# A change to a kernel

A Trainium2 kernel in raw Bass. Each change is traced through the code before it is run; then its result is given, and at the end why.

## The inputs

From the reference program:

~~~python
kernel_name = 'mk_conv_seq_d2_conv_nhwc64_0f0246'
~~~

The reference program's inputs, by name, type and shape:

~~~text
x: float32 [8, 256, 256, 64]
L0_conv_qkv_w: float32 [192, 64]
L0_conv_qkv_b: float32 [192]
L0_conv_proj_w: float32 [64, 64]
L0_conv_proj_b: float32 [64]
L0_conv_logit_scale: float32 [4, 1, 1]
L0_conv_cpb_w1: float32 [512, 2]
L0_conv_cpb_b1: float32 [512]
L0_conv_cpb_w2: float32 [4, 512]
L0_conv_norm1_g: float32 [64]
L0_conv_norm1_b: float32 [64]
L0_conv_norm2_g: float32 [64]
L0_conv_norm2_b: float32 [64]
L0_conv_fc1_w: float32 [256, 64]
L0_conv_fc1_b: float32 [256]
L0_conv_fc2_w: float32 [64, 256]
L0_conv_fc2_b: float32 [64]
L1_conv_w_real: float32 [64, 128, 128]
L1_conv_w_imag: float32 [64, 128, 128]
~~~

## The kernel

This version passes the check below. Parts that the changes do not touch are left out, as marked.

~~~python
from collections import namedtuple
from contextlib import ExitStack
import numpy as np
import concourse.bass as bass
from concourse import mybir
F32 = mybir.dt.float32
ALU = mybir.AluOpType
ACT = mybir.ActivationFunctionType
AX = mybir.AxisListType
P = 128
C = 64
HEADS, HD = 4, 16
WIN = 4
N = WIN * WIN
HID = 256
ROWS = 16
# ... lines 17 to 24 stand in the diff
MODES = 128
T = 256
# ... lines 27 to 29 left out
Group = namedtuple("Group", "base off")
# ... lines 31 to 63 left out
def swin_then_fourier(nc, x, qkv_wt, qkv_b, v_b, proj_wt, proj_b, logit_scale, cpb_w1t, cpb_b1, cpb_w2t,
                      n1g, n1b, n2g, n2b, fc1_wt, fc1_b, fc2_wt, fc2_b, w_real, w_imag,
                      coords, pick, parity, mean, dft, inverse, average, out, y, mix):
    B, H, W, _ = x.shape
    NS = B * H // ROWS
    G = NS * GPS
    BL1, NCH = out.shape[0], C
    HALF = W // 2
    xr = x.rearrange("b h w c -> (b h) w c")
    yr = y.rearrange("b h c w -> (b h) c w")
    with ExitStack() as ctx:
        def sb(name, cols):
            return ctx.enter_context(nc.sbuf_tensor(name, [P, cols], F32))
        def sem(name):
            return ctx.enter_context(nc.semaphore(name))
        ps = ctx.enter_context(nc.psum_tensor("ps", [P, 8, 512], F32))
        arena = sb("arena", 2 * T * C)
        used = [0]
        def carve(cols):
            a = used[0]
            used[0] += cols
            assert used[0] <= 2 * T * C
            return arena[:, a:a + cols]
        ident, ones = carve(P), carve(P)
        wqkv, bqkv = carve(3 * C), carve(3 * C)
        w1 = carve(HID)
        b1 = carve(2)
        w2 = carve(2 * C).rearrange("p (k n) -> p k n", k=2)
        wp = carve(C)
        wpe = carve(2 * C).rearrange("p (e n) -> p e n", e=2)
        wpb = carve(P)
# ... lines 95 to 101 stand in the diff
        relt = [carve(2 * N).rearrange("p (q m) -> p q m", q=2) for _ in range(2)]
        picks = carve(N * P).rearrange("p (m q) -> p m q", m=N)
        cw1, cco = carve(512), carve(RELS)
        cb1 = carve(4)
        cw2 = carve(4 * HEADS).rearrange("p (k h) -> p k h", k=4)
# ... lines 107 to 158 stand in the diff
        xT_sb, squared, logged, rooted, exped, oT_sb = (
            sem(n) for n in ("xT_sb", "squared", "logged", "rooted", "exped", "oT_sb"))
# ... lines 161 to 175 stand in the diff
        m_out = [sem(f"m_out{i}") for i in range(NB)]
        ch_in = [sem(f"ch_in{i}") for i in range(NB)]
        o_ps, o_act, o_dve, rows_out = sem("o_ps"), sem("o_act"), sem("o_dve"), sem("rows_out")
        def there(g):
            return not isinstance(g.base, int) or 0 <= g.base + g.off < G
        def need(eng, s, g, per=1):
            if there(g):
                assert isinstance(g.base, int) or PEEL + g.off >= 0
                eng.wait_ge(s, g.base * per + (g.off + 1) * per)
        def need_norms(eng, s, g, h):
            if there(g) or there(h):
                eng.wait_ge(s, h.base + (h.off + 3))
        def after(eng, *users):
            for s, g in users:
                if there(g):
                    need(eng, s, g)
                    return
        def settled(eng):
            eng.sem_inc(passed, 1)
        def before(g, n=1):
            return Group(g.base, g.off - n)
        def ring(g, n):
            return (g.off + (g.base if isinstance(g.base, int) else 0)) % n
# ... lines 199 to 206 left out
        def ago(s, k):
            return [Group(s, k - d) for d in range(LAG + 2)]
# ... lines 209 to 211 left out
        def _(sp):
# ... lines 213 to 258 left out
                for j in range(2):
                    mix_store(c2 - 1, j)
# ... lines 261 to 297 stand in the diff
                sp.wait_ge(m_out[j], 16 * (NCH // 2))
            def channel_in(b, cq, j, before):
                if before is not None:
# ... lines 301 to 307 stand in the diff
                    channel_in(b, 0, j, b * NCH + j + 1 - NB if b else None)
                with sp.Fori(1, NCH // NB) as cq:
                    for j in range(NB):
                        channel_in(b, cq, j, cq * NB + (b * NCH + j + 1 - NB))
        @block.tensor
        def _(pe):
            mm = pe.matmul
# ... lines 315 to 319 left out
            for k in range(4):
                ins = mm(tr[0:RELS, 0:HEADS], hid[:, k, :], cw2[:, k, :], start=(k == 0), stop=(k == 3))
            ins.then_inc(made, 1)
            pe.wait_ge(set_up, 8)
            for m in range(N):
                ins = mm(acc[:, 0:N * HEADS].rearrange("p (m h) -> p m h", h=HEADS)[:, m, :], picks[0:RELS, m, :],
                         table[0:RELS, :], start=True, stop=True)
            ins.then_inc(made, 1)
            pe.wait_ge(wts, 8)
# ... lines 329 to 334 stand in the diff
                    pe.wait_ge(v_sb, c2 * 2 + (j - 1))
                mm(mmb[j], wri[j][:, 0:P], dftm[:, 0:512], start=True, stop=False)
                mm(mmb[j], wri[j][:, P:2 * P], dftm[:, 512:1024], start=False, stop=True).then_inc(v_ps, 1)
            def mix_step2(c2, j, first):
# ... lines 339 to 341 left out
                for k in range(2):
                    for r in range(2):
                        ins = mm(ps[:, j, k * T:(k + 1) * T], vri[j][:, r * T + k * P:r * T + (k + 1) * P],
# ... lines 345 to 350 left out
            with pe.Fori(1, NCH // 2) as c2:
                for j in range(2):
                    mix_step(c2, j, False)
                for j in range(2):
# ... lines 355 to 441 stand in the diff
                                b = 1 - a
                                ins = mm(V1[b * C:b * C + C, :], ones[a * C:a * C + C, a * C:a * C + C],
                                         sq1x[a * C:a * C + C, :], start=True, stop=True, tile_position=(a * C, b * C))
                        if there(h):
                            for a in range(2):
                                ins = mm(V2[a * C:a * C + C, :], ones[a * C:a * C + C, a * C:a * C + C],
                                         sq2[a * C:a * C + C, :], start=True, stop=True, tile_position=(a * C, a * C))
                        ins.then_inc(var_ps, 1)
                def first_layer(g, kk, M, done):
# ... lines 451 to 461 stand in the diff
                    if there(g):
                        if kk == 0:
                            need(pe, gelu0, g)
                            need(pe, dn2_sb, before(g))
                        else:
                            need(pe, gelu1, g)
                        for a in range(2):
# ... lines 469 to 487 stand in the diff
                    pe.wait_ge(o_dve if j % 2 else o_act, cq * (NB // 2) + (b * (NCH // 2) + j // 2 + 1 - NB // 2))
                for k in range(2):
                    for r in range(2):
                        ins = mm(ps[:, j, k * T:(k + 1) * T], amat[j][:, r * T + k * P:r * T + (k + 1) * P],
# ... lines 492 to 500 left out
        def _(act):
# ... lines 502 to 513 left out
                mix_step(0, j, True)
            with act.Fori(1, NCH // 2) as c2:
# ... lines 516 to 534 stand in the diff
                        f(lss, ssc[ring(g, 2)], ACT.Ln, scale=LNUP).then_inc(logged, 1)
                def root_norm(g):
# ... lines 537 to 542 left out
                def exponent(g):
                    if there(g):
                        need(act, shifted, g)
# ... lines 546 to 555 stand in the diff
                        need(act, sq1x_in, before(g), 32)
                        f(sq1, D1, ACT.Square, bias=be1).then_inc(sq1_sb, 1)
# ... lines 558 to 564 stand in the diff
                        need_norms(act, var_ps, g, h)
                        k = slice(0 if there(g) else 1, 2 if there(h) else 1)
                        f(l12[:, k, :], VV[:, k, :], ACT.Ln, bias=eps).then_inc(l12_sb, 1)
                def root_norms(g, h):
                    if there(g) or there(h):
# ... lines 570 to 573 left out
                        f(r12[:, k, :], l12[:, k, :], ACT.Exp, scale=-0.5).then_inc(r12_sb, 1)
                def gelu(g, kk, M, ready, free, done):
                    if there(g):
# ... lines 577 to 595 stand in the diff
                act.wait_ge(o_ps, cq * NB + (b * NCH + j + 1))
                f(orow[:, :, :, bass.ds(cq * NB + j, 1)].rearrange("p k n c -> p (k n) c"),
                  ps[:, j, :].unsqueeze(2), ACT.Copy).then_inc(o_act, 1)
# ... lines 599 to 615 left out
        def _(dve):
# ... lines 617 to 648 left out
            for e in range(2):
                tt(relb[:, :, :, e], relt[0], relt[1], ALU.add).then_inc(set_up, 1)
            ts(scale, scale, float(np.float32(np.log(100.0))), None, ALU.min).then_inc(set_up, 1)
            dve.wait_ge(made, 7)
# ... lines 653 to 658 stand in the diff
                dve.wait_ge(m_ps, c2 * 2 + j + 1)
                if not first:
# ... lines 661 to 663 left out
                mix_step(0, j, True)
            with dve.Fori(1, NCH // 2) as c2:
# ... lines 666 to 681 stand in the diff
                        dve.tensor_reduce(ss, sq.rearrange("p (n d) -> p n d", d=HD), AX.X, ALU.add).then_inc(summed, 1)
                def clamp(g):
                    if there(g):
                        need(dve, summed, g)
                        need(dve, logged, before(g, 2))
                        ts(ssc[ring(g, 2)], ss, 1e-24, None, ALU.max).then_inc(clamped, 1)
                def turn_k(g):
# ... lines 689 to 695 stand in the diff
                        need(dve, S_ps, before(g))
                        dve.transpose(qT.rearrange("p s q n -> p (s q n)"), qe).then_inc(qT_sb, 1)
# ... lines 698 to 705 stand in the diff
                        need(dve, biased, g)
                        need(dve, shifted, before(g))
                        dve.tensor_reduce(mx.rearrange("p (n e) -> p n e", e=2), prob[ring(g, 2)].rearrange("p (n m e) -> p n e m", m=N, e=2), AX.X, ALU.max)\
                            .then_inc(maxed, 1)
                def sum_prob(g):
                    if there(g):
                        need(dve, exped, g)
                        dve.tensor_reduce(sm.rearrange("p (n e) -> p n e", e=2), prob[ring(g, 2)].rearrange("p (n m e) -> p n e m", m=N, e=2), AX.X, ALU.add)\
                            .then_inc(prob_sum, 1)
                def invert(g):
                    if there(g):
                        need(dve, prob_sum, g)
                        need(dve, probs, before(g))
                        dve.reciprocal(rs, sm).then_inc(prob_rec, 1)
# ... lines 720 to 765 stand in the diff
                                ps[:, j, :].unsqueeze(2)).then_inc(o_dve, 1)
            for i in range(2):
# ... lines 768 to 775 left out
        def _(pool):
            tt = pool.tensor_tensor
            pool.memset(ident, 0.0).then_inc(made_id, 1)
            pool.wait_ge(made_id, 1)
# ... lines 780 to 804 stand in the diff
                        need(pool, rooted, g)
                        r = rn[ring(g, 2)][:, 0]
                        tt(r, r, scale.unsqueeze(1).to_broadcast([P, SLOTS, HEADS]), ALU.mult).then_inc(scaled, 1)
                def norm_k(g):
                    if there(g):
# ... lines 810 to 816 stand in the diff
                    if there(g):
# ... lines 818 to 824 stand in the diff
                    if there(g):
                        need(pool, maxed, g)
                        pr = prob[ring(g, 2)].rearrange("p (n m e) -> p n m e", m=N, e=2)
                        tt(pr, pr, mx.rearrange("p (n e) -> p n e", e=2).unsqueeze(2).to_broadcast([P, N, N, 2]), ALU.subtract).then_inc(shifted, 1)
                def divide(g):
                    if there(g):
# ... lines 831 to 862 stand in the diff
    t = lambda n: np.ascontiguousarray(np.asarray(inputs[L0 + n]).T)
    row = lambda n: np.asarray(inputs[L0 + n]).reshape(1, -1)
# ... lines 865 to 890 left out
~~~

## The check

Each version is built for the chip and then run in the instruction-level simulator with its race detector on. The run must end, and the outputs must be finite and agree with the reference within bounds. A version can fail by a data race, a semaphore race, a deadlock, NaN or inf, wrong values, a read of memory that it has not written, or a refusal by the build. The simulator fills memory that was never written with NaN and refuses most reads of bytes that still belong to an earlier tile.

## Change 1, to the kernel above

~~~diff
--- before.py
+++ after.py
@@ -17,8 +17,7 @@
 QW = 32
 GPS = 4
 SLOTS = 8
-LAG = 7
-SWAP = 4
+LAG = 10
 PEEL = 16
 RELS = (2 * WIN - 1) ** 2
 KERNEL = 25
@@ -95,7 +94,9 @@
         bv, b2 = carve(HEADS), carve(HEADS)
         rsum = carve(8)
         par = carve(4)
-        g1, o1, g2, o2, be1, be2 = (carve(1) for _ in range(6))
+        offs = carve(4)
+        o1, o2, g1, g2 = (offs[:, i:i + 1] for i in range(4))
+        be1, be2, o12 = (carve(1) for _ in range(3))
         scale = carve(HEADS)
         eps, up = carve(1), carve(1)
         relb = carve(2 * 2 * N).rearrange("p (q m e) -> p q m e", q=2, e=2)
@@ -107,52 +108,54 @@
         hid = carve(4 * RELS).rearrange("p (k r) -> p k r", k=4)
         table = carve(HEADS)
         xin = carve(4 * P).rearrange("p (s n) -> p s n", s=4)
-        xT = carve(4 * P).rearrange("p (s n) -> p s n", s=4)
-        xTo = [carve(512) for _ in range(4)]
-        qkv = [carve(3 * 512).rearrange("p (w s n) -> p w s n", w=3, s=SLOTS) for _ in range(4)]
+        xT, xTc = carve(512), carve(512)
+        xr8 = [carve(512) for _ in range(8)]
+        qk = [carve(1024).rearrange("p (w s n) -> p w s n", w=2, s=SLOTS) for _ in range(2)]
+        vb = [carve(512) for _ in range(4)]
         sq = carve(1024)
         ss, ssc, lss = carve(C), [carve(C) for _ in range(2)], carve(C)
         rn = [carve(C).rearrange("p (w s h) -> p w s h", w=2, s=SLOTS) for _ in range(2)]
         kn = carve(512)
         qe = carve(1024)
-        kT = carve(512).rearrange("p (s q n) -> p s q n", s=SLOTS, q=2)
+        kT = carve(512)
         qT = carve(1024).rearrange("p (s q n) -> p s q n", s=SLOTS, q=2)
         prob = [carve(512) for _ in range(2)]
         mx, sm, rs = (carve(4 * SLOTS) for _ in range(3))
-        pT = carve(512).rearrange("p (s q h i) -> p s q h i", s=SLOTS, q=2, h=2)
+        pT = carve(512)
         vexp = carve(1024).rearrange("p (s h e d) -> p s h e d", s=SLOTS, h=HEADS, e=2)
-        oT = carve(512).rearrange("p (a s i) -> p a s i", a=2, i=N)
-        sq1, sq1x, sq2, x1T, dn2, yg = (carve(512) for _ in range(6))
+        oT = carve(512)
+        sq1, sq1x, sq2, dn2, yg = (carve(512) for _ in range(5))
+        x1T = [carve(512) for _ in range(4)]
         l12, r12 = (carve(1024).rearrange("p (k n) -> p k n", k=2) for _ in range(2))
-        x1o = [carve(512) for _ in range(4)]
         hT = [carve(1024).rearrange("p (a n) -> p a n", a=2) for _ in range(2)]
-        ystripe = [sb(f"ystripe{i}", ROWS * HALF)[:, :].rearrange("p (r q n) -> p r q n", r=ROWS, q=GPS)
+        ystripe = [sb(f"ystripe{i}", ROWS * HALF)[:, :].rearrange("p (r n) -> p r n", r=ROWS)
                    for i in range(2)]
         NB = 8
         dftm, invm, avgm = sb("dftm", 1024), sb("invm", 512), sb("avgm", 512)
         wri = [sb(f"wri{i}", 2 * P) for i in range(2)]
         vri = [sb(f"vri{i}", 512) for i in range(2)]
         amat = [sb(f"amat{i}", 512) for i in range(NB)]
-        xch = [sb(f"xch{i}", 512) for i in range(NB)]
+        rows = sb("rows", NB * 512)
+        xch = [rows[:, i * 512:(i + 1) * 512] for i in range(NB)]
+        kTx = rows[:, 0:2048].rearrange("p (c s q t) -> p c s q t", c=4, s=SLOTS, q=2)
+        pTx = rows[:, 2048:4096].rearrange("p (c q x h n) -> p c q x h n", c=4, q=2, x=SLOTS, h=2)
+        kTb = rows[:, 0:2048].rearrange("p (c n) -> p c n", c=4)
+        pTb = rows[:, 2048:4096].rearrange("p (c n) -> p c n", c=4)
         orow = arena[:, :].rearrange("p (k n c) -> p k n c", k=2, c=C)
         mmb = [ps[:, 4, :], ps[:, 5, :]]
         acc, tr = ps[:, 6, :], ps[:, 7, :]
         MA, MB = ps[:, 0:2, :], ps[:, 2:4, :]
-        PV = ps[:, 4:6, 0:256]
+        SB, PV = ps[:, 4, :], ps[:, 5, :]
         D1, H2 = ps[:, 6, :], ps[:, 7, :]
         VV = ps[:, 4:6, :]
         V1, V2 = VV[:, 0, :], VV[:, 1, :]
-        XT = MB[:, 0, :]
-        def S(sl):
-            return ps[:, 4 + sl // 4, 256:512]
-        def SC(sl):
-            return sl % 4 * 64
-        SR = ps[:, 4:6, 256:512].rearrange("p b (s n) -> p b s n", n=64)
+        XT = MB[:, :, 256:512]
         consts, made, set_up = sem("consts"), sem("made"), sem("set_up")
         made_id, wts = sem("made_id"), sem("wts")
         x_in, y_out = sem("x_in"), [sem("y_out0"), sem("y_out1")]
-        xT_ps, qkvA_ps, qkvB_ps, S_ps, pvA_ps, pvB_ps, proj_ps = (
-            sem(n + "_ps") for n in ("xT", "qkvA", "qkvB", "S", "pvA", "pvB", "proj"))
+        xT_ps, qk_ps, v_ps2, S_ps, pv_ps, proj_ps = (
+            sem(n + "_ps") for n in ("xT", "qk", "vproj", "S", "pv", "proj"))
+        xr_in, kTx_in, pTx_in, xTc_sb = sem("xr_in"), sem("kTx_in"), sem("pTx_in"), sem("xTc_sb")
         var_ps, fc1a_ps, fc1b_ps, fc2a_ps, fc2b_ps = (
             sem(n + "_ps") for n in ("var", "fc1a", "fc1b", "fc2a", "fc2b"))
         sq1x_in = sem("sq1x_in")
@@ -161,15 +164,15 @@
         sq1_sb, sq2_sb, l12_sb, r12_sb = (
             sem(n + "_sb") for n in ("sq1", "sq2", "l12", "r12"))
         gelu0, gelu1 = sem("gelu0"), sem("gelu1")
-        qkvA_sb, qkvB_sb, summed, clamped, kT_sb, qT_sb = (
-            sem(n) for n in ("qkvA_sb", "qkvB_sb", "summed", "clamped", "kT_sb", "qT_sb"))
+        qk_sb, vb_sb, summed, clamped, kT_sb, qT_sb = (
+            sem(n) for n in ("qk_sb", "vb_sb", "summed", "clamped", "kT_sb", "qT_sb"))
         biased, maxed, prob_sum, prob_rec, pT_sb = (
             sem(n) for n in ("biased", "maxed", "prob_sum", "prob_rec", "pT_sb"))
         dn1_sb, x1_sb, dn2_sb = sem("dn1_sb"), sem("x1_sb"), sem("dn2_sb")
-        xo_sb, v0_sb, v1_sb, scaled, kn_sb, qe_sb = (
-            sem(n) for n in ("xo_sb", "v0_sb", "v1_sb", "scaled", "kn_sb", "qe_sb"))
-        shifted, probs, x1o_sb, yg_sb, y_sb = (
-            sem(n) for n in ("shifted", "probs", "x1o_sb", "yg_sb", "y_sb"))
+        v0_sb, v1_sb, scaled, kn_sb, qe_sb = (
+            sem(n) for n in ("v0_sb", "v1_sb", "scaled", "kn_sb", "qe_sb"))
+        shifted, probs, yg_sb, y_sb = (
+            sem(n) for n in ("shifted", "probs", "yg_sb", "y_sb"))
         passed = sem("passed")
         w_in = [sem("w_in0"), sem("w_in1")]
         v_ps, v_sb, m_ps, m_sb = sem("v_ps"), sem("v_sb"), sem("m_ps"), sem("m_sb")
@@ -261,37 +264,56 @@
             for j in range(2):
                 mix_store(NCH // 2 - 1, j)
             def load_x(s, q, g):
-                need(sp, xT_ps, before(g))
-                for a in range(2):
-                    src = xr[bass.ds(s * ROWS, ROWS)][:, a * HALF + q * QW:a * HALF + q * QW + QW, :]
-                    for p in range(4):
-                        sp.dma_start(xin[:, p, a * C:a * C + C], src[:, p * 8:p * 8 + 8, :]).then_inc(x_in, 16)
+                if there(g):
+                    need(sp, xT_ps, before(g))
+                    for a in range(2):
+                        src = xr[bass.ds(s * ROWS + q * WIN, WIN)][:, a * HALF:(a + 1) * HALF, :]
+                        sp.dma_start(xin[:, :, a * C:a * C + C], src.rearrange("r p c -> p r c")).then_inc(x_in, 16)
+            def copy_x(g):
+                if there(g):
+                    need(sp, xT_sb, g)
+                    sp.dma_start(xr8[ring(g, 8)], xT).then_inc(xr_in, 16)
+            def spread_p(g):
+                if there(g):
+                    need(sp, pT_sb, g)
+                    for c in range(4):
+                        r = slice(32 * c, 32 * c + 32)
+                        sp.dma_start(pTb[r, c, :], pT[r, :]).then_inc(pTx_in, 16)
             def swap_halves(g):
                 if there(g):
                     need(sp, sq1_sb, g)
                     for a in range(2):
                         sp.dma_start(sq1x[a * C:a * C + C, :], sq1[(1 - a) * C:(2 - a) * C, :]).then_inc(sq1x_in, 16)
+            def spread_k(g):
+                if there(g):
+                    need(sp, kT_sb, g)
+                    for c in range(4):
+                        r = slice(32 * c, 32 * c + 32)
+                        sp.dma_start(kTb[r, c, :], kT[r, :]).then_inc(kTx_in, 16)
             def store_y(s, h):
                 need(sp, y_sb, h)
                 for a in range(2):
                     sp.dma_start(
                         yr[bass.ds(s * ROWS, ROWS), :, a * HALF:(a + 1) * HALF].rearrange("r c n -> c r n"),
-                        ystripe[ring(h, 8) // GPS][a * C:(a + 1) * C].rearrange("p r q n -> p r (q n)")).then_inc(y_out[ring(h, 8) // GPS], 16)
+                        ystripe[ring(h, 8) // GPS][a * C:(a + 1) * C]).then_inc(y_out[ring(h, 8) // GPS], 16)
+            def turn(b, k):
+                copy_x(Group(b, k - 1))
+                spread_p(Group(b, k - 5))
+                swap_halves(Group(b, k - 7))
+                spread_k(Group(b, k - 3))
             for i in range(PEEL):
                 load_x(i // GPS, i % GPS, Group(i, 0))
-                swap_halves(Group(i, -SWAP))
-                if i % GPS == 0 and i >= 12:
-                    store_y((i - 12) // GPS, Group(i - 12, GPS - 1))
+                turn(i, 0)
             with sp.Fori(2, NS // 2) as d:
                 for k in range(8):
                     load_x(d * 2 + k // GPS, k % GPS, Group(d * 8, k))
-                    swap_halves(Group(d * 8, k - SWAP))
+                    turn(d * 8, k)
                     if k % GPS == 0:
-                        store_y(d * 2 + (k // GPS - 3), Group(d * 8, k - 12 + GPS - 1))
-            for i in range(G, G + 9):
-                swap_halves(Group(i, -SWAP))
+                        store_y(d * 2 + (k // GPS - 4), Group(d * 8, k - 16 + GPS - 1))
+            for i in range(G, G + 13):
+                turn(i, 0)
                 if i % GPS == 0:
-                    store_y((i - 12) // GPS, Group(i - 12, GPS - 1))
+                    store_y((i - 16) // GPS, Group(i - 16, GPS - 1))
             for i in range(2):
                 sp.wait_ge(y_out[i], 16 * NS)
             for j in range(2):
@@ -301,7 +323,7 @@
                     sp.wait_ge(o_ps, before)
                 c = cq * NB + j
                 sp.dma_start(amat[j][:, :], mix[bass.ds(c, 1)].rearrange("a p n -> (a p) n")).then_inc(ch_in[j], 16)
-                sp.dma_start(xch[j][:, :].rearrange("p (k n) -> p k n", k=2),
+                sp.dma_start(xch[j].rearrange("p (k n) -> p k n", k=2),
                              y[b].rearrange("(k t) c n -> t k c n", k=2)[:, :, bass.ds(c, 1), :].rearrange("t k c n -> t k (c n)")).then_inc(ch_in[j], 16)
             for b in range(BL1):
                 for j in range(NB):
@@ -329,6 +351,10 @@
             mm(tr[:, 0:HEADS], wpb[0:C + 1, :], bv[0:C + 1, :], start=True, stop=True).then_inc(made, 1)
             pe.wait_ge(wts, 9)
             mm(tr[:, 0:HEADS], ones, b2, start=True, stop=True).then_inc(made, 1)
+            pe.wait_ge(wts, 10)
+            for k in range(2):
+                ins = mm(tr[:, k * 4:k * 4 + 4], w1[0:C, k * P:(k + 1) * P], offs[0:C, :], start=True, stop=True)
+            ins.then_inc(made, 1)
             def mix_step(c2, j, first):
                 pe.wait_ge(w_in[j], c2 * 32 + 32)
                 if not first:
@@ -355,87 +381,91 @@
                     mix_step2(c2, j, False)
             pe.wait_ge(m_sb, NCH)
             pe.wait_ge(set_up, 15)
-            pe.wait_ge(wts, 10)
-            pe.wait_ge(made_id, 3)
+            pe.wait_ge(wts, 12)
+            pe.wait_ge(made_id, 4)
             def step(s, k):
-                i0, i1, i2, i3, i4, i5, i6, i7, i8 = ago(s, k)
+                i0, i1, i2, i3, i4, i5, i6, i7, i8, i9, i10, i11 = ago(s, k)
                 def turn_x(g):
                     if there(g):
-                        need(pe, x_in, g, 16 * 8)
-                        after(pe, (gelu1, i6), (qkvB_sb, before(g)))
+                        need(pe, x_in, g, 16 * 2)
+                        after(pe, (gelu1, i9), (xT_sb, before(g)))
                         for p in range(4):
-                            ins = pe.transpose(XT[:, p * P:(p + 1) * P], xin[:, p, :], ident)
+                            ins = pe.transpose(XT[:, p // 2, :].rearrange("p (x r j e) -> p r x e j", x=N, r=2, e=2)[:, p % 2],
+                                               xin[:, p, :], ident)
                         ins.then_inc(xT_ps, 1)
-                def project_qkv(g, pp, M, done):
-                    if there(g):
-                        if pp == 0:
-                            need(pe, xT_sb, g)
-                            after(pe, (gelu0, i6), (qkvA_sb, before(g)))
-                        for pl in range(2):
+                def project_qk(g):
+                    if there(g):
+                        need(pe, xT_sb, g)
+                        after(pe, (gelu0, i9), (qk_sb, before(g)))
+                        for p in range(4):
                             for a in range(2):
-                                ins = mm(M[:, a, pl * 256:pl * 256 + 3 * C], xT[a * C:a * C + C, 2 * pp + pl, :],
-                                         wqkv[a * C:a * C + C, :], start=True, stop=True, tile_position=(a * C, 0))
-                        ins.then_inc(done, 1)
+                                ins = mm(MA[:, a, p * P:(p + 1) * P], xT[a * C:a * C + C, p * P:(p + 1) * P],
+                                         wqkv[a * C:a * C + C, 0:2 * C], start=True, stop=True, tile_position=(a * C, 0))
+                        ins.then_inc(qk_ps, 1)
+                def project_v(g):
+                    if there(g):
+                        need(pe, xTc_sb, g)
+                        after(pe, (gelu1, i9), (vb_sb, before(g)))
+                        for c in range(4):
+                            for a in range(2):
+                                ins = mm(MB[:, a, c * C:(c + 1) * C],
+                                         xTc[a * C:a * C + C, c * P:(c + 1) * P],
+                                         wqkv[a * C:a * C + C, 2 * C:3 * C], start=True, stop=True, tile_position=(a * C, 0))
+                        ins.then_inc(v_ps2, 1)
                 def scores(g):
                     if there(g):
                         need(pe, qT_sb, g)
-                        need(pe, kT_sb, g)
-                        if there(i5) or there(i7):
-                            need_norms(pe, l12_sb, i5, i7)
+                        need(pe, kTx_in, g, 16 * 4)
+                        if there(i8) or there(i10):
+                            need_norms(pe, l12_sb, i8, i10)
                         else:
-                            after(pe, (oT_sb, i4), (biased, before(g)))
+                            need(pe, biased, before(g))
                         settled(pe)
-                        for sl in range(SLOTS):
+                        sv = SB.rearrange("p (q a c m e) -> p q a c m e", q=2, a=2, c=4, e=2)
+                        for a in range(2):
                             for q in range(2):
                                 for e in range(2):
-                                    c0 = SC(sl) + q * 32
-                                    for cg in range(4):
-                                        r = slice(32 * cg, 32 * cg + 32)
-                                        ins = mm(S(sl)[r, c0 + e:c0 + 32:2], qT[r, sl, q, e:64:2],
-                                                 kT[r, sl, q, e:32:2], start=True, stop=True,
-                                                 tile_position=(32 * cg, 32 * cg))
+                                    for p in range(4):
+                                        ins = mm(sv[32 * p:32 * p + 32, q, a, :, :, e], qT[:, a * 4 + p, q, e:64:2],
+                                                 kTx[:, :, a * 4 + p, q, e:32:2], start=True, stop=True,
+                                                 tile_position=(0, 32 * p))
                         ins.then_inc(S_ps, 1)
-                def weighted(g, d, done):
-                    if there(g):
-                        if d == 0:
-                            need(pe, pT_sb, g)
-                            need(pe, v0_sb, g)
-                            need(pe, v1_sb, g)
-                            if there(i2):
-                                need(pe, biased, i2)
-                            else:
-                                need_norms(pe, l12_sb, i5, i7)
+                def weighted(g):
+                    if there(g):
+                        need(pe, pTx_in, g, 16 * 4)
+                        need(pe, v0_sb, g)
+                        need(pe, v1_sb, g)
+                        if there(i8) or there(i10):
+                            need_norms(pe, l12_sb, i8, i10)
                         else:
-                            need(pe, pvA_ps, g)
+                            need(pe, oT_sb, before(g))
                         settled(pe)
-                        for sl in range(SLOTS):
-                            c0 = (sl // 2 % 2 * 4 + sl // 4 * 2 + sl % 2) * 32 + d * N
-                            for h in range(HEADS):
-                                for b in range(2):
-                                    cg = 2 * b + d
-                                    r = slice(32 * cg, 32 * cg + 32)
-                                    ins = mm(PV[32 * h:32 * h + 32, b, c0:c0 + N], vexp[r, sl, h, :, :],
-                                             pT[r, sl, h // 2, h % 2, :], start=True, stop=True,
-                                             tile_position=(32 * cg, 32 * h))
-                        ins.then_inc(done, 1)
+                        ov = PV.rearrange("p (a s c n) -> p a s c n", a=2, s=4, c=4)
+                        for a in range(2):
+                            for c in range(4):
+                                for h in range(HEADS):
+                                    ins = mm(ov[32 * h:32 * h + 32, a, :, c, :], vexp[:, a * 4 + c, h, :, :],
+                                             pTx[:, :, h // 2, a * 4 + c, h % 2, :], start=True, stop=True,
+                                             tile_position=(0, 32 * h))
+                        ins.then_inc(pv_ps, 1)
                 def project(g):
                     if there(g):
                         need(pe, oT_sb, g)
                         need(pe, x1_sb, before(g))
-                        d1 = D1.rearrange("p (s e n) -> p s e n", s=4, e=2)
+                        d1 = D1.rearrange("p (x e) -> p x e", e=2)
                         for e in range(2):
                             for a in range(2):
-                                ins = mm(d1[a * C:a * C + C, :, e, :], wpe[:, e, :], oT[:, a, :, :],
+                                ins = mm(d1[a * C:a * C + C, :, e], wpe[:, e, :], oT[:, a * 256:(a + 1) * 256],
                                          start=True, stop=True, tile_position=(0, a * C))
                         ins.then_inc(proj_ps, 1)
                 def variances(g, h):
                     if there(g) or there(h):
                         need(pe, sq1x_in, g, 32)
                         need(pe, sq2_sb, h)
-                        if there(i3):
-                            need(pe, oT_sb, i3)
-                        else:
-                            need_norms(pe, l12_sb, i5, i7)
+                        need(pe, biased, i4)
+                        need(pe, oT_sb, i6)
+                        if not (there(i4) and there(i6)) and (there(i8) or there(i10)):
+                            need_norms(pe, l12_sb, i8, i10)
                         settled(pe)
                         if there(g):
                             for a in range(2):
@@ -451,11 +481,12 @@
                     if there(g):
                         if kk == 0:
                             need(pe, x1_sb, g)
-                            after(pe, (qkvA_sb, i0), (gelu0, before(g)))
+                            after(pe, (qk_sb, i2), (gelu0, before(g)))
                         else:
-                            after(pe, (qkvB_sb, i0), (gelu1, before(g)))
+                            after(pe, (vb_sb, i2), (gelu1, before(g)))
+                            need(pe, xT_sb, i1)
                         for a in range(2):
-                            ins = mm(M[:, a, :], w1[a * C:a * C + C, kk * P:(kk + 1) * P], x1T[a * C:a * C + C, :],
+                            ins = mm(M[:, a, :], w1[a * C:a * C + C, kk * P:(kk + 1) * P], x1T[ring(g, 4)][a * C:a * C + C, :],
                                      start=True, stop=True, tile_position=(a * C, 0))
                         ins.then_inc(done, 1)
                 def second_layer(g, kk, done):
@@ -469,19 +500,18 @@
                             ins = mm(H2[a * C:a * C + C, :], w2[:, kk, :], hT[kk][:, a, :],
                                      start=(kk == 0), stop=(kk == 1), tile_position=(0, a * C))
                         ins.then_inc(done, 1)
-                scores(i2)
-                project(i4)
-                second_layer(i6, 0, fc2a_ps)
-                second_layer(i6, 1, fc2b_ps)
+                first_layer(i9, 0, MA, fc1a_ps)
+                first_layer(i9, 1, MB, fc1b_ps)
+                weighted(i6)
+                scores(i4)
+                project(i7)
+                second_layer(i9, 0, fc2a_ps)
+                second_layer(i9, 1, fc2b_ps)
                 turn_x(i0)
-                weighted(i3, 0, pvA_ps)
-                weighted(i3, 1, pvB_ps)
-                project_qkv(i0, 0, MA, qkvA_ps)
-                project_qkv(i0, 1, MB, qkvB_ps)
-                variances(i4, i6)
-                first_layer(i5, 0, MA, fc1a_ps)
-                first_layer(i5, 1, MB, fc1b_ps)
-            over_groups(pe, step, 1)
+                project_qk(i1)
+                project_v(i1)
+                variances(i7, i9)
+            over_groups(pe, step, 4)
             def channel(b, cq, j, first):
                 pe.wait_ge(ch_in[j], cq * 32 + (b * (NCH // NB) + 1) * 32)
                 if not first:
@@ -516,19 +546,14 @@
                 for j in range(2):
                     mix_step(c2, j, False)
             def step(s, k):
-                i0, i1, i2, i3, i4, i5, i6, i7, i8 = ago(s, k)
+                i0, i1, i2, i3, i4, i5, i6, i7, i8, i9, i10, i11 = ago(s, k)
                 def keep_x(g):
                     if there(g):
                         need(act, xT_ps, g)
-                        need(act, qkvB_ps, before(g))
-                        need(act, xo_sb, before(g))
-                        f(xT.rearrange("p s (n j e) -> p (s n) j e", j=WIN, e=2),
-                          XT.rearrange("p (n e j) -> p n j e", e=2, j=WIN), ACT.Copy).then_inc(xT_sb, 1)
-                def square(g):
-                    if there(g):
-                        need(act, qkvB_sb, g)
-                        need(act, summed, before(g))
-                        f(sq, qkv[ring(g, 4)][:, 0:2].rearrange("p w s n -> p (w s n)"), ACT.Square).then_inc(squared, 1)
+                        need(act, v_ps2, before(g))
+                        need(act, xr_in, before(g), 16)
+                        need(act, xTc_sb, before(g))
+                        f(xT.rearrange("p (x b n) -> p b x n", x=N, b=2), XT.rearrange("p b (x n) -> p b x n", x=N), ACT.Copy).then_inc(xT_sb, 1)
                 def log_norm(g):
                     if there(g):
                         need(act, clamped, g)
@@ -546,10 +571,9 @@
                         f(prob[ring(g, 2)], prob[ring(g, 2)], ACT.Exp).then_inc(exped, 1)
                 def keep_o(g):
                     if there(g):
-                        need(act, pvB_ps, g)
+                        need(act, pv_ps, g)
                         need(act, proj_ps, before(g))
-                        f(oT.rearrange("p a (s b j) i -> p b (a s) (j i)", b=2, j=2),
-                          PV.rearrange("p b (s n) -> p b s n", n=32), ACT.Copy).then_inc(oT_sb, 1)
+                        f(oT, PV, ACT.Copy).then_inc(oT_sb, 1)
                 def square1(g):
                     if there(g):
                         need(act, proj_ps, g)
@@ -558,7 +582,7 @@
                 def square2(g):
                     if there(g):
                         need(act, fc2b_ps, g)
-                        need_norms(act, var_ps, i5, i7)
+                        need_norms(act, var_ps, i8, i10)
                         f(sq2, H2, ACT.Square, bias=be2).then_inc(sq2_sb, 1)
                 def log_norms(g, h):
                     if there(g) or there(h):
@@ -577,19 +601,18 @@
                         need(act, ready, g)
                         need(act, free, before(g))
                         f(hT[kk], M, ACT.Gelu, bias=b1[:, kk:kk + 1]).then_inc(done, 1)
-                gelu(i6, 0, MA, fc1a_ps, fc2a_ps, gelu0)
-                gelu(i6, 1, MB, fc1b_ps, fc2b_ps, gelu1)
-                square(i1)
-                square1(i4)
+                gelu(i9, 0, MA, fc1a_ps, fc2a_ps, gelu0)
+                gelu(i9, 1, MB, fc1b_ps, fc2b_ps, gelu1)
+                square1(i7)
+                keep_o(i6)
                 act.preload_act_table_set(EXP_SET)
-                log_norm(i1)
-                root_norm(i1)
+                log_norm(i2)
+                root_norm(i2)
+                square2(i9)
+                exponent(i4)
                 keep_x(i0)
-                square2(i6)
-                keep_o(i3)
-                exponent(i2)
-                log_norms(i4, i6)
-                root_norms(i4, i6)
+                log_norms(i7, i9)
+                root_norms(i7, i9)
                 act.preload_act_table_set(GELU_SET)
             over_groups(act, step, 4)
             def put(b, cq, j):
@@ -653,6 +676,9 @@
             dve.tensor_copy(be1, tr[:, 0:1]).then_inc(wts, 1)
             dve.wait_ge(made, 8)
             ts(be2, b2[:, 0:1], tr[:, 0:1], None, ALU.subtract).then_inc(wts, 1)
+            dve.wait_ge(made, 9)
+            tt(b1, b1, tr[:, 0:8:4], ALU.add).then_inc(wts, 1)
+            tt(o12, o1, o2, ALU.add).then_inc(wts, 1)
             dve.wait_ge(set_up, 14)
             dve.tensor_copy(rsum[:, 0:1], eps).then_inc(set_up, 1)
             def mix_step(c2, j, first):
@@ -666,16 +692,26 @@
                 for j in range(2):
                     mix_step(c2, j, False)
             def step(s, k):
-                i0, i1, i2, i3, i4, i5, i6, i7, i8 = ago(s, k)
-                def qkv_out(g, pp, M, ready, done):
-                    if there(g):
-                        need(dve, ready, g)
-                        if pp == 0:
-                            need(dve, v1_sb, before(g, 4))
-                        tt(qkv[ring(g, 4)][:, :, 4 * pp:4 * pp + 4, :].rearrange("p w s n -> p s w n"),
-                           M.rearrange("p a (s n) -> p (a s) n", s=2)[:, :, 0:3 * C].rearrange("p s (w n) -> p s w n", w=3),
-                           bqkv.rearrange("p (w n) -> p w n", w=3).unsqueeze(1).to_broadcast([P, 4, 3, C]),
-                           ALU.add).then_inc(done, 1)
+                i0, i1, i2, i3, i4, i5, i6, i7, i8, i9, i10, i11 = ago(s, k)
+                def qk_out(g):
+                    if there(g):
+                        need(dve, qk_ps, g)
+                        need(dve, qe_sb, before(g, 2))
+                        tt(qk[ring(g, 2)].rearrange("p w s n -> p s w n"),
+                           MA.rearrange("p a (s w n) -> p (a s) w n", s=4, w=2),
+                           bqkv[:, 0:2 * C].rearrange("p (w n) -> p w n", w=2).unsqueeze(1).to_broadcast([P, SLOTS, 2, C]),
+                           ALU.add).then_inc(qk_sb, 1)
+                def v_out(g):
+                    if there(g):
+                        need(dve, v_ps2, g)
+                        need(dve, v1_sb, before(g, 4))
+                        dve.tensor_copy(vb[ring(g, 4)].rearrange("p (a n) -> p a n", a=2), MB[:, :, 0:256]).then_inc(vb_sb, 1)
+                def regroup_x(g):
+                    if there(g):
+                        need(dve, xT_sb, g)
+                        need(dve, v_ps2, before(g))
+                        dve.tensor_copy(xTc.rearrange("p (c s t) -> p c s t", c=4, s=4),
+                                        xT.rearrange("p (s c t) -> p c s t", s=4, c=4)).then_inc(xTc_sb, 1)
                 def sum_squares(g):
                     if there(g):
                         need(dve, squared, g)
@@ -689,7 +725,7 @@
                     if there(g):
                         need(dve, kn_sb, g)
                         need(dve, S_ps, before(g))
-                        dve.transpose(kT.rearrange("p s q n -> p (s q n)"), kn).then_inc(kT_sb, 1)
+                        dve.transpose(kT, kn).then_inc(kT_sb, 1)
                 def turn_q(g):
                     if there(g):
                         need(dve, qe_sb, g)
@@ -698,8 +734,9 @@
                 def bias(g):
                     if there(g):
                         need(dve, S_ps, g)
-                        tt(prob[ring(g, 2)].rearrange("p (b s n) -> p b s n", b=2, n=64), SR,
-                           relb.rearrange("p q m e -> p (q m e)").unsqueeze(1).unsqueeze(2).to_broadcast([P, 2, 4, 64]),
+                        tt(prob[ring(g, 2)].rearrange("p (q x t) -> p q x t", q=2, x=SLOTS),
+                           SB.rearrange("p (q x t) -> p q x t", q=2, x=SLOTS),
+                           relb.rearrange("p q m e -> p q (m e)").unsqueeze(2).to_broadcast([P, 2, SLOTS, 2 * N]),
                            ALU.add).then_inc(biased, 1)
                 def maximum(g):
                     if there(g):
@@ -720,46 +757,46 @@
                 def turn_prob(g):
                     if there(g):
                         need(dve, probs, g)
-                        need(dve, pvB_ps, before(g))
-                        dve.transpose(pT.rearrange("p s q h i -> p (s q h i)"), prob[ring(g, 2)]).then_inc(pT_sb, 1)
+                        need(dve, pv_ps, before(g))
+                        dve.transpose(pT, prob[ring(g, 2)]).then_inc(pT_sb, 1)
                 def normed1(g):
                     if there(g):
-                        need_norms(dve, r12_sb, i5, i7)
+                        need_norms(dve, r12_sb, i8, i10)
                         need(dve, x1_sb, before(g))
                         stt(D1, D1, be1, r12[:, 0, :], ALU.add, ALU.mult).then_inc(dn1_sb, 1)
                 def add1(g):
                     if there(g):
                         need(dve, dn1_sb, g)
-                        need(dve, xo_sb, g)
-                        need(dve, fc1b_ps, before(g))
-                        need(dve, x1o_sb, before(g))
-                        stt(x1T, D1, g1, xTo[ring(g, 4)], ALU.mult, ALU.add).then_inc(x1_sb, 1)
+                        need(dve, xr_in, g, 16)
+                        need(dve, y_sb, before(g, 4))
+                        stt(x1T[ring(g, 4)], D1, g1, xr8[ring(g, 8)], ALU.mult, ALU.add).then_inc(x1_sb, 1)
                 def normed2(g):
                     if there(g):
-                        need_norms(dve, r12_sb, i5, i7)
+                        need_norms(dve, r12_sb, i8, i10)
                         need(dve, yg_sb, before(g))
                         stt(dn2, H2, be2, r12[:, 1, :], ALU.add, ALU.mult).then_inc(dn2_sb, 1)
                 def gain2(g):
                     if there(g):
                         need(dve, dn2_sb, g)
                         need(dve, y_sb, before(g))
-                        ts(yg, dn2, g2, None, ALU.mult).then_inc(yg_sb, 1)
-                normed1(i5)
-                add1(i5)
-                normed2(i7)
-                bias(i2)
-                turn_prob(i3)
-                maximum(i2)
-                gain2(i7)
-                sum_squares(i1)
-                clamp(i1)
-                turn_k(i1)
-                qkv_out(i0, 0, MA, qkvA_ps, qkvA_sb)
-                qkv_out(i0, 1, MB, qkvB_ps, qkvB_sb)
-                turn_q(i1)
-                sum_prob(i2)
-                invert(i2)
-            over_groups(dve, step, 4)
+                        ts(yg, dn2, g2, o12, ALU.mult, ALU.add).then_inc(yg_sb, 1)
+                regroup_x(i1)
+                normed1(i8)
+                add1(i8)
+                turn_prob(i5)
+                normed2(i10)
+                gain2(i10)
+                sum_squares(i2)
+                clamp(i2)
+                bias(i4)
+                maximum(i4)
+                turn_k(i3)
+                turn_q(i3)
+                qk_out(i1)
+                v_out(i1)
+                sum_prob(i4)
+                invert(i4)
+            over_groups(dve, step, 8)
             def put(b, cq, j):
                 dve.wait_ge(o_ps, cq * NB + (b * NCH + j + 1))
                 dve.tensor_copy(orow[:, :, :, bass.ds(cq * NB + j, 1)].rearrange("p k n c -> p (k n) c"),
@@ -780,25 +817,25 @@
             pool.affine_select(out=ident, in_=ident, compare_op=ALU.not_equal, fill=1.0, base=0,
                                pattern=[[-1, P]], channel_multiplier=1).then_inc(made_id, 1)
             pool.memset(qe, 0.0).then_inc(made_id, 1)
-            pool.wait_ge(made_id, 3)
+            pool.memset(rows[:, :], 0.0).then_inc(made_id, 1)
+            pool.wait_ge(made_id, 4)
             pool.wait_ge(consts, consts_in)
             pool.wait_ge(set_up, 15)
             def step(s, k):
-                i0, i1, i2, i3, i4, i5, i6, i7, i8 = ago(s, k)
-                def add_o1(g):
-                    if there(g):
-                        need(pool, xT_sb, g)
-                        need(pool, x1_sb, before(g, 4))
-                        tt(xTo[ring(g, 4)].rearrange("p (s e n) -> p s e n", s=4, e=2),
-                           xT.rearrange("p s (n e) -> p s e n", e=2),
-                           o1.unsqueeze(2).unsqueeze(3).to_broadcast([P, 4, 2, C]), ALU.add).then_inc(xo_sb, 1)
+                i0, i1, i2, i3, i4, i5, i6, i7, i8, i9, i10, i11 = ago(s, k)
+                def square(g):
+                    if there(g):
+                        need(pool, qk_sb, g)
+                        need(pool, summed, before(g))
+                        q = qk[ring(g, 2)].rearrange("p w s n -> p (w s n)")
+                        tt(sq, q, q, ALU.mult).then_inc(squared, 1)
                 def expand_v(g):
                     if there(g):
-                        need(pool, qkvB_sb, g)
-                        need(pool, pvB_ps, before(g))
+                        need(pool, vb_sb, g)
+                        need(pool, pv_ps, before(g))
                         for e, done in ((0, v0_sb), (1, v1_sb)):
                             tt(vexp.rearrange("p s h e d -> p (s h) e d")[:, :, e, :],
-                               qkv[ring(g, 4)][:, 2].rearrange("p s (h d) -> p (s h) d", h=HEADS),
+                               vb[ring(g, 4)].rearrange("p (n d) -> p n d", d=HD),
                                par[:, e:e + 1].unsqueeze(2).to_broadcast([P, 32, HD]), ALU.mult).then_inc(done, 1)
                 def scale_norm(g):
                     if there(g):
@@ -810,7 +847,7 @@
                         need(pool, rooted, g)
                         need(pool, kT_sb, before(g))
                         tt(kn.rearrange("p (n d) -> p n d", d=HD),
-                           qkv[ring(g, 4)][:, 1].rearrange("p s (h d) -> p (s h) d", d=HD),
+                           qk[ring(g, 2)][:, 1].rearrange("p s (h d) -> p (s h) d", d=HD),
                            rn[ring(g, 2)][:, 1].rearrange("p s h -> p (s h)").unsqueeze(2).to_broadcast([P, 32, HD]),
                            ALU.mult).then_inc(kn_sb, 1)
                 def norm_q(g):
@@ -818,7 +855,7 @@
                         need(pool, scaled, g)
                         need(pool, qT_sb, before(g))
                         tt(bass.AP(tensor=qe.tensor, offset=qe.offset, ap=[qe.ap[0], [64, 16], [48, 2], [1, HD]]),
-                           qkv[ring(g, 4)][:, 0].rearrange("p s (q h d) -> p (s q) h d", q=2, h=2),
+                           qk[ring(g, 2)][:, 0].rearrange("p s (q h d) -> p (s q) h d", q=2, h=2),
                            rn[ring(g, 2)][:, 0].rearrange("p s (q h) -> p (s q) h", q=2).unsqueeze(3).to_broadcast([P, 16, 2, HD]),
                            ALU.mult).then_inc(qe_sb, 1)
                 def shift(g):
@@ -831,32 +868,25 @@
                         need(pool, prob_rec, g)
                         pr = prob[ring(g, 2)].rearrange("p (n m e) -> p n m e", m=N, e=2)
                         tt(pr, pr, rs.rearrange("p (n e) -> p n e", e=2).unsqueeze(2).to_broadcast([P, N, N, 2]), ALU.mult).then_inc(probs, 1)
-                def add_o2(g):
-                    if there(g):
-                        need(pool, x1_sb, g)
-                        need(pool, y_sb, before(g, 4))
-                        tt(x1o[ring(g, 4)], x1T, o2.to_broadcast([P, 512]), ALU.add).then_inc(x1o_sb, 1)
                 def add2(g):
                     if there(g):
                         need(pool, yg_sb, g)
-                        need(pool, x1o_sb, g)
                         r = ring(g, 8)
                         if r % GPS == 0:
                             if there(before(g, 8)):
                                 pool.wait_ge(y_out[r // GPS], g.base * 4 + (g.off - r) * 4)
-                        v = "p (n r j) -> p n r j"
-                        tt(ystripe[r // GPS][:, :, r % GPS, :].rearrange("p r (n j) -> p n r j", j=WIN),
-                           yg.rearrange(v, r=ROWS, j=WIN), x1o[ring(g, 4)].rearrange(v, r=ROWS, j=WIN),
+                        v = "p (x r j e) -> p x r e j"
+                        tt(ystripe[r // GPS][:, r % GPS * WIN:(r % GPS + 1) * WIN, :].rearrange("p r (x e j) -> p x r e j", x=N, j=WIN),
+                           yg.rearrange(v, r=WIN, j=WIN, e=2), x1T[ring(g, 4)].rearrange(v, r=WIN, j=WIN, e=2),
                            ALU.add).then_inc(y_sb, 1)
-                divide(i3)
-                add_o2(i5)
-                add_o1(i1)
-                shift(i2)
-                add2(i7)
-                scale_norm(i1)
-                norm_k(i1)
-                norm_q(i1)
-                expand_v(i2)
+                divide(i5)
+                square(i2)
+                expand_v(i5)
+                add2(i10)
+                shift(i4)
+                scale_norm(i2)
+                norm_k(i2)
+                norm_q(i2)
             over_groups(pool, step, 8)
 def arrays_of(inputs):
     L0, L1 = "L0_conv_", "L1_conv_"
~~~

### Trace

1. The diff, hunk by hunk.
- `LAG` 7 to 10; `SWAP` removed.
- `offs` (4 columns) holds `o1, o2, g1, g2`; new `o12`.
- New `xTc`, `xr8` (8 slots), `qk` (2), `vb` (4), `x1T` (4). `kTx/kTb` and `pTx/pTb` alias `rows`, which also holds `xch`. PSUM: `SB` bank 4, `PV` bank 5, `XT` the upper halves of banks 2 and 3.
- Semaphores `xr_in, kTx_in, pTx_in, xTc_sb, qk_ps, v_ps2, pv_ps, qk_sb, vb_sb` added.
- SP: `load_x` issues 2 DMAs; new `copy_x`, `spread_p`, `spread_k`; stores lag 16; tail runs to `G + 13`.
- PE: setup matmul on `offs`; `turn_x` writes a rearranged `XT`; full-row `scores` and `weighted`; new order.
- ACT: `square` removed; `keep_x`, `keep_o` rewritten.
- DVE: `b1`, `o12` setup; `qk_out`, `v_out`, `regroup_x`; `add1` reads `xr8`.
- Pool: memset of `rows`; `square` added; `add_o1`, `add_o2` removed.

2. Space. Arena additions: `xTc` 512, `xr8` 4096 for 2048, `qk`+`vb` 4096 for 6144, `x1T` 2048 for 2560, `offs`/`o12` +1. Net +1 column. The printed carves total about 27,500 of 32,768. `rows` replaces `xch` at equal size, so both fit.

3. Setup counts. `wts` was 10 and two increments are added: PE waits 12. `made` was 8 and one is added: DVE waits 9. `made_id` now counts 4. The loads of `o1..g2` into `offs` are left out.

4. `turn_x` output. `"p (x r j e) -> p r x e j"` with x=16, r=2, e=2 on 256 columns gives j=4, so 128 fp32 elements per transpose with steps 16, 1, 2. p=0,1 go to bank 2 and p=2,3 to bank 3. The Trainium skill, PSUM — Partial Sum Buffer, limits its warning on stepped transpose outputs to 1- and 2-byte elements; these are 4-byte. Each transpose clears bits of its bank, and the accumulating `H2` group is in bank 7.

5. Banks 2 and 3. At step t PE runs `first_layer(i9,1)`, `turn_x(i0)`, `project_v(i1)`.
- `turn_x` waits `gelu1` of i9.
- `first_layer` at t+1 waits `vb_sb` of i2 (the `v_out` of step t) and `xT_sb` of i1.
- Can ACT's `keep_x(t)` read the upper halves while PE writes `MB[:, a, c*C:]` in `project_v(t-1)`? `need(act, v_ps2, before(g))` closes it.
- Can DVE's `v_out(t-1)` and ACT's `keep_x(t)` read banks 2 and 3 together? Both start once `v_ps2` reaches group t-1. `keep_x` waits on `xT_ps, v_ps2, xr_in, xTc_sb`, and none of these is `vb_sb`. `v_out` waits on `v_ps2` and `v1_sb`. Neither waits on the other.

The same page states that two engines on one bank and quadrant collide, read against read and disjoint columns included. This first occurs at t=1: `keep_x(1)` against `v_out(0)`.

6. The early steps, where i9 does not exist. `turn_x(g)` falls back to `xT_sb` of g-1 only. PE step 2 runs `turn_x(2)` once `x_in` and `xT_sb` of group 1 arrive. DVE's `v_out(0)` at step 1 reads banks 2 and 3 after `v_ps2 >= 1`. `xT_sb` for group 1 comes from `keep_x(1)`, which by step 5 does not follow `v_out(0)`. PE's earlier waits in step 2 (`first_layer`, `weighted`, `scores`, `project`) have no group yet, and `variances` at step 1 is absent too. So a PE write into banks 2 and 3 is unordered with a DVE read of them. The columns differ (256:512 against 0:256), but the bank and quadrants are the same. From t=9 on, `first_layer` waits `vb_sb`, which closes this pair but not the pair in step 5.

7. `project_v(g)` over the previous `MB[:, :, 0:256]`. Early on it waits `vb_sb` of g-1. Later it waits `gelu1`, which follows the `first_layer` that waited `vb_sb` of i2, the same group g-1. Is it ordered against `keep_x(g+1)`? That waits on `v_ps2` of g. And `keep_x(g)`? `xTc_sb` of g implies `xT_sb` of g. All three hold.

8. Bank 0/1. `project_qk` writes row tile a into bank a, so the tiles use different banks. `first_layer(i9,0)` waits `qk_sb` of i2, and `project_qk` waits `gelu0` or `qk_sb`. `keep_x(g)` overwrites `xT` after `v_ps2` of g-1, whose matmuls follow `project_qk(g-1)` in order.

9. Banks 4 and 5. `weighted` and `scores` wait `l12_sb` once i8 exists. `variances` waits `biased` of i4 and `oT_sb` of i6, which also cover the next step's writes through that chain. Early steps wait `biased` or `oT_sb` of g-1. No gap found here.

10. DMA counts.
- `x_in` takes 32 per group, and the next load waits `xT_ps`.
- `xr_in`: `copy_x(g+1)` waits `xT_sb` of g+1, and `keep_x(g+1)` waited `xr_in` of g, so only one copy is in flight.
- `kTx_in`: `spread_k(g+1)` follows `kT_sb` of g+1, and `turn_k` waited `S_ps` of g. That protects both `kTb` and `kT`.
- `pTx_in` is guarded the same way through `pv_ps`.

11. `xr8` reuse. `copy_x(g)` writes slot g%8, last read by `add1(g-8)` at DVE step g. The copy waits `keep_x(g)`, ACT step g. Earlier in that step ACT ran `gelu(g-9)`, then `square1(g-7)`, which waits `proj_ps` of g-7. `project(g-7)` waits `x1_sb` of g-8, which orders the copy behind the read.

12. Other rings.
- `x1T`: `add1(g)` waits `y_sb` of g-4. `first_layer(g-4)` precedes that through `yg_sb`.
- `qk`: `qk_out` waits `qe_sb` of g-2, the last Pool reader in its step.
- `vb`: `v_out(g)` at step g+1 waits `v1_sb` of g-4, from Pool step g+1. That `expand_v` needs `pv_ps` of g-5, PE step g+1, early in the step. Pool's `divide` and `square` before it depend on step g work, so there is no cycle.

13. `rows`. The memset makes the off-diagonal blocks zero. `spread_k(0)` follows Pool's `norm_k`, which is behind `made_id >= 4`. The later `channel_in` writes follow `y_out`, and those follow all attention work.

14. Stores. With the peel store gone, d=2 stores stripes 0 and 1 at k=0 and k=4. At k=0 it waits `y_sb >= 4`, group 3, done at step 13. `add2(8)` at step 18 waits `y_out[0] >= 32`, which SP issues at iteration 16. The tail i=G..G+12 stores stripes NS-4..NS-1, and `swap_halves(G-1)` falls at G+6. The trip counts inside `over_groups` are left out; PE with unroll 4 uses only `ring(g, 4)`.

15. Weighing. Counts, rings and space close. The open fault is banks 2 and 3. ACT's `keep_x(g)` read and DVE's `v_out(g-1)` read have no order in any step. In steps 2 to 8, PE's `turn_x` write is also unordered with the previous `v_out`. Both are bank conflicts on disjoint columns, met from step 1 and from step 2, before any value error could show. The forecast is a data race of the PSUM bank kind; a pass needs the check to miss these overlaps.

Verdict before the run: it fails with a data race (chance of passing: 35 in 100).

### Result

The version failed with a data race.

~~~text
PsumBankConflict: PSUM bank conflict (core 0): Activation READ(ps) and the earlier DVE READ(ps) both use PSUM bank 2, partitions 0-31, and nothing orders them: the earlier instruction is DVE instruction #98 and engine Activation is only synchronized with DVE instructions through #96.
Prior Instruction I-7036 : DVE TensorCopy wait:S[vproj_ps]>=1 out=[dt.float32@arena_set+12016:[[32768, 128], [1, 512]]] in=[dt.float32@ps_set+1024:[[4096, 128], [512, 2], [1, 256]]]  update:S[vb_sb]++1
Current Instruction I-5750 : ACT Activation wait:S[xTc_sb]>=1 out=[dt.float32@arena_set+4848:[[32768, 128], [16, 2], [32, 16], [1, 16]]] in=[dt.float32@ps_set+1280:[[4096, 128], [512, 2], [1, 256]], 0, 1, 0] func=ActivationFunctionType.Copy  update:S[xT_sb]++1
~~~

## Trying a fix

Step 5 found it: `Activation READ(ps)` is `keep_x(1)`, and DVE instruction #98 is `v_out(0)`, which increments `vb_sb`. Both read bank 2. The wait `xTc_sb>=1` orders ACT only through #96. `keep_x` must also wait for `vb_sb` of the previous group.

~~~diff
--- before.py
+++ after.py
@@ -552,4 +552,5 @@
                         need(act, xT_ps, g)
                         need(act, v_ps2, before(g))
+                        need(act, vb_sb, before(g))
                         need(act, xr_in, before(g), 16)
                         need(act, xTc_sb, before(g))
~~~

`keep_x(g)` now follows `v_out(g-1)`. The early `turn_x(g)` waits `xT_sb` of g-1, so it follows `v_out(g-2)` too, which closes step 6. No cycle appears: at step t, `v_out(i1)` and the DVE work before it need nothing that ACT does after `keep_x(i0)`. No storage or increment changes. The remaining risk is a later conflict or wrong value from the wide rewrite that the first stop hid. Chance of passing: 82 in 100.

The patched version passed the check.

The run passed, the patched version was not run on a chip, and the added line was tested alone. It cures the fault: `keep_x(g)` now follows `v_out(g-1)`. That gives up the overlap of ACT's copy with `v_out` and the DVE work just before it. Through `xT_sb` it also orders `turn_x`, so step 6 needs no further edit. The old `v_ps2` wait in `keep_x` is now implied by the new one.

## Why change 1 failed

The rule is in the Trainium skill, PSUM — Partial Sum Buffer: two engines on one bank and quadrant collide, two reads on disjoint columns included. On a chip the overlap would mean an error status and mostly wrong data in the readers (not run). Before the change `turn_x` waited `gelu1` or `qkvB_sb`, so `keep_x`, behind `xT_ps`, followed the previous group's `qkv_out` reads.

The trace in hindsight. Step 5 decided it, naming `keep_x(1)` against `v_out(0)`, the pair in the message.

Step 2's "about 27,500" is false: the printed carves total 30,416, which still fits in 32,768.

The second fault of step 6, `turn_x` against `v_out`, was not reported. Step 15's "steps 2 to 8" for this fault is one step too long: in step 8 `project(i7)`, which runs before `turn_x`, waits `x1_sb` of group 0, and `add1` raises that in DVE's step 8, after `v_out(6)` of step 7.

Steps 3 and 14 rested on left-out lines (the `offs` loads, `over_groups`). The patched version leaves these lines as they were and passed, so the check found no fault in them.

To carry over. When a change packs a second buffer into spare columns of a PSUM bank, list every access to that bank and find a semaphore chain between each pair that shares a 32-partition quadrant and runs on different engines, two readers included; a shared wait on the same producer does not order them.
